# A change to a kernel

A Trainium2 kernel in raw Bass. Each change is traced through the code before it is run; then its result is given, and at the end why.

## The inputs

From the reference program:

~~~python
kernel_name = 'mk_gnn_preln_d1_gnn_r8_4bba0d'
~~~

The reference program's inputs, by name, type and shape:

~~~text
x: float32 [12500, 128]
src: int32 [400000]
dst: int32 [400000]
edge_attr_20: float32 [400000, 20]
edge_weight: float32 [400000]
L0_gnn_W_in2f: float32 [128, 128]
L0_gnn_W_f1: float32 [128, 20]
L0_gnn_b_f1: float32 [128]
L0_gnn_W_f2: float32 [128, 128]
L0_gnn_b_f2: float32 [128]
L0_gnn_W_o1: float32 [128, 128]
L0_gnn_b_o1: float32 [128]
L0_gnn_W_o2: float32 [128, 128]
L0_gnn_b_o2: float32 [128]
~~~

## The kernel

This version passes the check below. Parts that the changes do not touch are left out, as marked.

~~~python
import numpy as np
import concourse.bass as bass
from concourse import mybir
from contextlib import ExitStack
F32, BF16, I32, U16 = mybir.dt.float32, mybir.dt.bfloat16, mybir.dt.int32, mybir.dt.uint16
ALU = mybir.AluOpType
ACT = mybir.ActivationFunctionType
AX = mybir.AxisListType
LANES = 128
TILES_U = 4
UNIT = LANES * TILES_U
UNITS_P = 2
PAIR = UNIT * UNITS_P
TILES_P = TILES_U * UNITS_P
# ... lines 15 to 20 stand in the diff
NODE_G = 4
GROUP = NODE_G * NODE_P
H_TILES = 4
H_GROUP = H_TILES * LANES
# ... lines 25 to 27 left out
H_FROM = 28
# ... lines 29 to 32 left out
SIZES = [112, 112, 112, 112, 112, 80, 60, 40, 28, 16]
# ... lines 34 to 40 left out
BUFS = 3
SEG_LAG = 8
# ... lines 43 to 55 left out
class Count:
    def __init__(self, base, per_iter=0, i=None):
        self.base, self.per_iter, self.i = base, per_iter, i
    def value(self, times=1, plus=0):
        fixed = self.base * times + plus
        return fixed if self.i is None else self.i * (self.per_iter * times) + fixed
    def over(self, ways):
        return Count(self.base // ways, self.per_iter // ways, self.i)
def wait_for(eng, sem, at, times=1, plus=0):
    v = at.value(times, plus)
    if at.i is None and v <= 0:
        return
    eng.wait_ge(sem, v)
def build(nc, n_nodes, n_edges, n_real, F, R, t):
    n_units = n_edges // UNIT
    n_pairs = n_units // UNITS_P
    n_tiles = n_edges // LANES
    rounds = len(SIZES)
    starts = [sum(SIZES[:r]) for r in range(rounds + 1)]
    assert starts[rounds] == n_units and n_units % CHUNK == 0
    chunks = n_units // CHUNK
# ... lines 77 to 79 left out
    assert n_nodes <= n_pad and NODE_P == BUCKETS
# ... lines 81 to 84 left out
    h_full = n_nodes // LANES
    h_rest_rows = n_nodes - h_full * LANES
    assert h_rows >= n_nodes + WINDOW - 1
    x_chunks = [(0, 1), (1, H_AHEAD)] + [(g, min(g + 4, n_h)) for g in range(H_AHEAD, n_h, 4)]
# ... lines 89 to 94 stand in the diff
    fill_rows = CAP - FILLED
    zero_cols = fill_rows // LANES * ROW
    mid_step = CHUNK // 2
    first_item, first_sum = [0], [0]
    items_of = {}
    for r in range(rounds):
        some = TOGETHER[TILES_R[r]]
        per = BUCKETS // some
        for j in range(per):
            at = starts[r + 1] + SEG_LAG + (j * SIZES[r + 1] // per if r + 1 < rounds else j)
            items_of.setdefault(at, []).append((r, j))
        first_item.append(first_item[r] + per)
# ... lines 107 to 112 stand in the diff
    with ctx:
        def sb(name, shape, dt=F32, stack=ctx):
            return stack.enter_context(nc.sbuf_tensor(name, shape, dt))
        def ps(name, shape, dt=F32):
            return ctx.enter_context(nc.psum_tensor(name, shape, dt))
        def sem(name):
            return ctx.enter_context(nc.semaphore(name))
        ident = sb("ident", [LANES, LANES])
        ident_bf = sb("ident_bf", [LANES, LANES], BF16)
        before = sb("before", [LANES, LANES], BF16)
# ... lines 123 to 126 left out
        iota = sb("iota", [LANES, NODE_P])
        seed_row = sb("seed_row", [1, BUFS, BUCKETS])
        lane = sb("lane", [LANES, 1])
        eps = sb("eps", [LANES, 1])
# ... lines 131 to 136 stand in the diff
        bias_f2 = sb("bias_f2", [LANES, F])
        bias_o1 = sb("bias_o1", [F, 1])
        bias_gelu = sb("bias_gelu", [F, 1])
        bias_lin = sb("bias_lin", [F, 1])
        bias_o2 = sb("bias_o2", [NODE_P, F])
        last_row = sb("last_row", [LANES, rounds])
# ... lines 143 to 146 left out
        win_first = sb("win_first", [1, n_pairs], I32)
        win_limit = sb("win_limit", [1, n_pairs])
        win_row = sb("win_row", [LANES, n_pairs])
        win_i = sb("win_i", [LANES, n_pairs], I32)
# ... lines 151 to 156 left out
        src_i = sb("src_i", [LANES, r_tiles], I32)
        quot = sb("quot", [LANES, r_tiles], I32)
        same_l = sb("same_l", [LANES, 2, CHUNK])
        dst_i = sb("dst_i", [CHUNK, UNIT], I32)
# ... lines 161 to 167 stand in the diff
        act1 = sb("act1", [F, 2, UNIT])
        pick = sb("pick", [LANES, 2, UNIT], BF16)
        hg = sb("hg", [LANES, 2, TILES_U, F])
        msg = sb("msg", [LANES, RING, TILES_U, ROW])
# ... lines 172 to 181 left out
        with ExitStack() as ahead_only:
# ... lines 183 to 186 left out
            h_parts = sb("h_parts", [LANES, H_DEEP, H_TILES, PARTS, F], BF16, ahead_only)
        agg = sb("agg", [F, rows_l, NODE_P])
        seg = sb("seg", [LANES, SEGS, SLOT_T, ROW])
        seg_hot = sb("seg_hot", [LANES, SEGS, SLOT_T, NODE_P])
        x_out = sb("x_out", [NODE_P, DEEP, NODE_G, F])
# ... lines 192 to 197 stand in the diff
        p_z = ps("p_z", [LANES, BANK])
        p_w = [ps(f"p_w{v}", [LANES, TILES_U, F]) for v in range(2)]
        p_h = ps("p_h", [LANES, TILES_U, F])
        p_pos = ps("p_pos", [LANES, BANK])
        p_iota = ps("p_iota", [LANES, BANK])
        p_out = [p_z, p_pos]
# ... lines 204 to 216 left out
        s_zrow = sem("s_zrow")
        s_scaled = sem("s_scaled")
        s_red = sem("s_red")
        s_prep = sem("s_prep")
# ... lines 221 to 226 stand in the diff
        s_go = sem("s_go")
        s_e16 = [sem(f"s_e16{q}") for q in range(chunks)]
        s_reach, s_reach_ld = sem("s_reach"), sem("s_reach_ld")
        s_win_row = sem("s_win_row")
# ... lines 231 to 234 left out
        s_attr = [sem(f"s_attr{q}") for q in range(2)]
# ... lines 236 to 239 left out
        s_z, s_gelu, s_smu, s_w, s_pick, s_ph, s_hg, s_msg, s_key = (
            sem(n) for n in ("s_z", "s_gelu", "s_smu", "s_w", "s_pick", "s_ph", "s_hg", "s_msg", "s_key"))
# ... lines 242 to 244 left out
        g_ld, g_win, g_z, g_gelu, g_smu, g_w, g_ph, g_hg, g_msg, g_keyed, g_hot, g_seg, g_agg, g_clear = (
            sem(n) for n in ("g_ld", "g_win", "g_z", "g_gelu", "g_smu", "g_w", "g_ph", "g_hg", "g_msg", "g_keyed", "g_hot",
                             "g_seg", "g_agg", "g_clear"))
# ... lines 248 to 261 left out
        assert last_groups * NODE_G == last_rows
        def peel(rnd):
            return PEEL_FIRST if rnd == 0 else PEEL if rnd < LOOPED else SIZES[rnd] // BODY
        def h_ready(p):
            return min(n_h, H_AHEAD + max(0, p - H_LAND))
        def h_at(st, lag):
            at = st.c - H_FROM - lag
            if st.i is not None or st.rnd > 0 or at < 0 or at % 2:
                return None
            g = H_AHEAD + at // 2
# ... lines 272 to 278 left out
        class Item:
            def __init__(self, rnd, j, i=None, per=0):
                self.rnd, self.tiles, self.some = rnd, TILES_R[rnd], TOGETHER[TILES_R[rnd]]
                self.x = Count(first_item[rnd] + j, per, i)
# ... lines 283 to 286 left out
                self.n = Count(first_sum[rnd] + (j // 2 if pair else j), per // 2, i)
# ... lines 288 to 290 left out
        class Beat:
            def __init__(self, rnd, i, c):
                self.rnd, self.i, self.c = rnd, i, c
            def first(self, back):
                return starts[self.rnd] + self.c - back
            def has(self, back=0):
                return self.i is not None or 0 <= self.first(back) < n_units
            def at(self, back=0):
                return Count(self.first(back), BODY if self.i is not None else 0, self.i)
            def pair(self, back=0):
                return Count(self.first(back) // 2, BODY // 2 if self.i is not None else 0, self.i)
            def rnd_of(self, back=0):
                return self.rnd if self.first(back) >= starts[self.rnd] or self.i is not None else self.rnd - 1
            def opens(self, back=0):
# ... lines 305 to 310 stand in the diff
                return (self.c - back) % 2
            def ring(self, back=0):
                return (self.c - back) % RING
            def items(self, back=0):
                if self.i is None:
                    return [Item(r, j) for r, j in items_of.get(self.first(back), ())]
                return [Item(self.rnd - 1, self.c - SEG_LAG - back, self.i, BODY)] if self.rnd > 0 else []
            def group(self, back=0):
                g = self.first(back) - n_units - SEG_LAG
                return g if self.i is None and 0 <= g < n_groups else None
        def beats(eng, step, tail=True):
            for rnd in range(rounds):
                for c in range(BODY * peel(rnd)):
                    step(Beat(rnd, None, c))
                if peel(rnd) < SIZES[rnd] // BODY:
                    with eng.Fori(peel(rnd), SIZES[rnd] // BODY) as i:
                        for c in range(BODY):
                            step(Beat(rnd, i, c))
            for c in range(SEG_LAG + n_groups + TAIL_MORE if tail else 1):
                step(Beat(rounds, None, c))
# ... lines 331 to 339 left out
        def _(sp):
            def load_x(k):
                lo, hi = (g * H_TILES for g in x_chunks[k])
                if hi <= h_full:
                    sp.dma_start(x_all[:, lo:hi, :], x_view[:, lo:hi, :]).then_inc(s_x[k], 16)
                else:
# ... lines 346 to 352 stand in the diff
            sp.dma_start(bias_f2[:, :], t["biases"][0, 0, :].partition_broadcast(LANES)).then_inc(s_ld, 16)
            sp.dma_start(win_i[:, :], t["dst_first"][0, :].partition_broadcast(LANES)).then_inc(s_firsts, 16)
            sp.dma_start(unit_first[:, :], t["unit_first"]).then_inc(s_firsts, 16)
# ... lines 356 to 365 stand in the diff
                             h_parts[:, g % H_DEEP, :, :, :].rearrange("p n s f -> p n (s f)")).then_inc(s_hst[g % H_DEEP], 16)
            sp.wait_ge(s_pool, 5)
            sp.wait_ge(s_first, 16)
# ... lines 369 to 375 stand in the diff
                sp.sem_inc(s_carry, 1)
                sp.dma_start(ends[:, q, :], ends16[:, bass.ds(p.value() * PAIR, PAIR)].to_broadcast([LANES, PAIR])
                             ).then_inc(s_ends[q], 16)
                first = sp.value_load(win_first[0:1, bass.ds(p.value(), 1)], min_val=0, max_val=n_nodes - 1)
                if p.i is None:
                    ready = h_ready(p.base)
# ... lines 382 to 384 left out
                sp.sem_inc(s_carry, 1)
                sp.dma_start(win[:, q, :], h3[bass.ds(first, WINDOW), :]).then_inc(s_win[q], 16)
            def load_buckets(it):
                if it.x.i is None and it.x.base == first_item[it.rnd]:
# ... lines 389 to 393 left out
                sp.sem_inc(s_carry, 1)
                rows = bucket_rows[it.rnd % BUFS][bass.ds(it.bucket, it.some), 0:it.tiles * LANES, :]
                sp.dma_start(seg[:, it.slot, 0:it.some * it.tiles, :].rearrange("p (l n) f -> p l (n f)", l=it.some),
                             rows.rearrange("l (p n) f -> p l (n f)", n=it.tiles)).then_inc(s_segld[it.slot], 16)
# ... lines 398 to 403 stand in the diff
                    load_buckets(it)
                if st.i is None and st.rnd == chunks and st.c == 0:
                    sp.wait_ge(s_prep, PREPS * chunks)
                    for q in range(chunks):
# ... lines 408 to 410 left out
                if st.i is None and st.rnd == rounds - 2 and st.c % LOADS_EVERY == 0 and st.c // LOADS_EVERY < DEEP:
# ... lines 412 to 414 left out
            def node_loads(g, turn):
                deep, before = g % DEEP, turn * (n_groups // DEEP) + g // DEEP
                sp.wait_ge(s_out[deep], 48 * before)
                rows = slice(g * NODE_G, (g + 1) * NODE_G)
                for lo, hi in lots:
                    sp.dma_start(x_out[lo:hi, deep, :, :], x_rows[lo:hi, rows, :]).then_inc(s_xl[deep], 16)
# ... lines 421 to 424 left out
                for k in range(DEEP):
                    sp.wait_ge(s_out[k], 48 * turns * (n_groups // DEEP))
            beats(sp, step)
            all_stored(1)
# ... lines 429 to 438 stand in the diff
                all_stored(2)
            if_general(sp, everywhere)
# ... lines 441 to 446 stand in the diff
            pool.iota(lane[:, :], pattern=[[0, 1]], base=0, channel_multiplier=1,
                      allow_small_or_imprecise_dtypes=True)
            pool.iota(iota[:, :], pattern=[[1, NODE_P]], base=0, channel_multiplier=0,
                      allow_small_or_imprecise_dtypes=True)
            pool.iota(iota_bf[:, :], pattern=[[1, BUCKETS]], base=0, channel_multiplier=0,
                      allow_small_or_imprecise_dtypes=True)
            pool.iota(win_limit[:, :], pattern=[[H_GROUP, n_pairs]], base=H_GROUP * (H_AHEAD - H_LAND) - WINDOW, channel_multiplier=0,
                      allow_small_or_imprecise_dtypes=True)
            pool.iota(seed_row[:, :, :], pattern=[[buf_rows // SPACE, BUFS], [1, BUCKETS]], base=0, channel_multiplier=0,
# ... lines 456 to 459 left out
            for m in (ident, ident_bf):
                pool.affine_select(out=m[:, :], in_=m[:, :], compare_op=ALU.not_equal, fill=1.0, base=0,
                                   pattern=[[-1, LANES]], channel_multiplier=1).then_inc(s_pool, 1)
            pool.affine_select(out=before[:, :], in_=before[:, :], compare_op=ALU.is_gt, fill=0.0, base=0,
                               pattern=[[1, LANES]], channel_multiplier=-1).then_inc(s_pool2, 1)
            pool.affine_select(out=not_before[:, :], in_=not_before[:, :], compare_op=ALU.is_ge, fill=0.0, base=0,
                               pattern=[[-1, LANES]], channel_multiplier=1).then_inc(s_pool2, 1)
            pool.memset(attr[:, :, :], 1.0).then_inc(s_pool, 1)
            def scatter(n, slot, tiles=TILES_U):
# ... lines 469 to 471 left out
                pool.sem_inc(s_go, 1)
                for k in range(tiles):
                    pool.indirect_dma_start(out=sorted_rows[:, :],
                                            out_offset=bass.IndirectOffsetOnAxis(ap=row_idx[:, slot, k:k + 1], axis=0),
                                            in_=msg[:, slot, k, :], in_offset=None).then_inc(s_scat[slot], 16)
            def step(st):
# ... lines 478 to 484 left out
                if st.has(1):
                    n = st.at(1)
                    scatter(n, st.ring(1), TILES_U if n.i is not None else max(0, min(TILES_U, real_tiles - n.base * TILES_U)))
# ... lines 488 to 495 left out
            def everywhere():
                rows = seg[:, :, :, :].rearrange("p a b c -> p (a b c)").bitcast(BF16)[:, 0:TILES_U * PARTS * F].rearrange(
                    "p (k f) -> p k f", k=TILES_U)
                pool.wait_ge(s_seg, first_item[rounds])
                with pool.Fori(0, n_units) as u:
                    pool.wait_ge(g_ld, u * 32 + 32)
                    pool.sem_inc(s_go, 1)
                    for k in range(TILES_U):
                        pool.indirect_dma_start(out=rows[:, k, :], out_offset=None, in_=h3[:, :],
                                                in_offset=bass.IndirectOffsetOnAxis(ap=g_dst[:, k:k + 1], axis=0),
# ... lines 506 to 510 left out
        def _(act):
# ... lines 512 to 514 left out
            def cast_round(r):
# ... lines 516 to 518 left out
                act.copy(dst_u[:, :], dst_i[:, :]).then_inc(s_cast, 1)
            def store_round(r):
                act.wait_ge(s_cast, r + 1)
                act.dma_start(ends16[0, r * CHUNK * UNIT:(r + 1) * CHUNK * UNIT].rearrange("(p e) -> p e", e=UNIT), dst_u[:, :]
                              ).then_inc(s_e16[r], 16)
            def deviations(lo, hi):
                act.wait_ge(s_ag, hi)
                cols = slice(lo * H_TILES, hi * H_TILES)
                act.activation(rstd[:, cols], mean_var[:, cols, 1], ACT.Sqrt, bias=eps[:, :]).then_inc(s_sqrt, 1)
# ... lines 528 to 536 left out
            def transposed(g):
# ... lines 538 to 540 left out
                act.copy(hT[:, g % 2, :, :], p_seg[0][:, :].rearrange("p (k n) -> p k n", k=H_TILES)).then_inc(s_hTs, 1)
            def first_part(g):
# ... lines 543 to 545 left out
                act.copy(h_parts[:, g % H_DEEP, :, 0, :], p_seg[1][:, :].rearrange("p (k n) -> p k n", k=H_TILES)).then_inc(s_h0, 1)
            def second_part(g):
                act.wait_ge(s_hr, g + 1)
                act.copy(h_parts[:, g % H_DEEP, :, 1, :], h_rest[:, :, :]).then_inc(s_h1, 1)
            def store_h(g):
                act.wait_ge(s_h2, g + 1)
                act.dma_start(h3_view[:, g * H_TILES:(g + 1) * H_TILES, :],
                              h_parts[:, g % H_DEEP, :, :, :].rearrange("p n s f -> p n (s f)")).then_inc(s_hst[g % H_DEEP], 16)
# ... lines 554 to 566 stand in the diff
            transposed(1)
            first_part(0)
            second_part(0)
            transposed(2)
# ... lines 571 to 576 stand in the diff
            act.wait_ge(s_weight, 16)
            def gelu_of(n, v):
                wait_for(act, s_z, n, 1, 1)
                wait_for(act, s_smu, n, 1, -1)
                act.activation(gelu[:, v, :], p_z[:, :], ACT.Gelu, scale=SMU_S).then_inc(s_gelu, 1)
            def keys(n, slot, rnd):
                wait_for(act, s_scat[slot], n.over(RING), 16 * TILES_U)
                act.activation(msg[:, slot, :, F], node_p[:, bass.ds(n.value(TILES_U), TILES_U)], ACT.Copy,
                               bias=float(LANES * (rnd + 1))).then_inc(s_key, 1)
            def weigh(n, v):
                wait_for(act, s_ph, n, 1, 1)
                wait_for(act, s_msg, n, 1, -1)
                for k in range(TILES_U):
                    last = act.activation(hg[:, v, k, :], p_h[:, k, :], ACT.Copy, scale=weight[:, bass.ds(n.value(TILES_U, k), 1)])
                last.then_inc(s_hg, 1)
            def limits(n, slot, rnd):
                wait_for(act, s_idx, n, 1, 1 - RING)
                tiles = bass.ds(n.value(TILES_U), TILES_U)
                act.activation(place_max[:, slot, :], node_l[:, tiles], ACT.Identity, scale=float(SPACE), bias=last_row[:, rnd:rnd + 1])
                act.activation(start_at[:, slot, :], earlier[:, tiles], ACT.Copy).then_inc(s_limit, 1)
            def add_to_bias(n, v):
                if n.i is None and n.base == 0:
                    act.wait_ge(s_bank, 1)
                wait_for(act, s_msg, n, 1, -1)
                act.copy(p_w[v][:, :, :], bias_f2[:, :].unsqueeze(1).to_broadcast([LANES, TILES_U, F])).then_inc(s_bias, 1)
            def step(st):
                if st.has(0):
                    gelu_of(st.at(), st.v())
# ... lines 605 to 622 left out
                if st.has(0) and st.rnd == 0:
                    n = st.c if st.i is None else st.i * BODY + st.c
# ... lines 625 to 627 left out
                if st.has(0) and st.rnd == 1:
                    fill(2, st.c if st.i is None else st.i * BODY + st.c)
# ... lines 630 to 633 left out
                if st.has(1):
                    weigh(st.at(1), st.v(1))
                    keys(st.at(1), st.ring(1), st.rnd_of(1))
                if st.has(0):
                    if st.chunk() is not None:
                        act.wait_ge(s_prep, PREPS * (st.chunk() + 1))
                    if st.rnd == 0 and st.i is None and st.c == 0:
# ... lines 641 to 646 stand in the diff
                    node_stores(st.group(6), 0)
            def hidden_out(g, turn):
                b, n = g % 2, turn * n_groups + g
                act.wait_ge(s_u, n + 1)
# ... lines 651 to 655 left out
            def node_stores(g, turn):
                deep, n = g % DEEP, turn * n_groups + g
                act.wait_ge(s_of, n + 1)
                rows = slice(g * NODE_G, (g + 1) * NODE_G)
                for lo, hi in lots:
                    act.dma_start(out_rows[lo:hi, rows, :], x_out[lo:hi, deep, :, :]).then_inc(s_out[deep], 16)
                if g < last_groups:
                    act.dma_start(out_last[:, rows, :], x_out[full_lanes:full_lanes + 1, deep, :, :]).then_inc(s_out[deep], 16)
                else:
                    act.sem_inc(s_out[deep], 16)
            beats(act, step)
            def everywhere():
                with act.Fori(0, n_units) as u:
                    act.wait_ge(g_z, u + 1)
                    act.activation(gelu[:, 0, :], p_z[:, :], ACT.Gelu, scale=SMU_S).then_inc(g_gelu, 1)
                    act.wait_ge(g_ph, u + 1)
                    for k in range(TILES_U):
                        last = act.activation(hg[:, 0, k, :], p_h[:, k, :], ACT.Copy, scale=weight[:, bass.ds(u * TILES_U + k, 1)])
# ... lines 674 to 681 left out
        def _(dve):
            n_red = [0]
            def link(ins):
                ins.then_inc(s_red, 1)
                n_red[0] += 1
                dve.wait_ge(s_red, n_red[0])
# ... lines 688 to 699 left out
            def node_scale(lo, hi, n):
                dve.wait_ge(s_sqrt, n)
                cols = slice(lo * H_TILES, hi * H_TILES)
                dve.reciprocal(rstd[:, cols], rstd[:, cols]).then_inc(s_rstd, 1)
            def node_shift(lo, hi, n):
                dve.wait_ge(s_rstd, n)
                cols = slice(lo * H_TILES, hi * H_TILES)
                dve.scalar_tensor_tensor(shift[:, cols], mean_var[:, cols, 0], -1.0, rstd[:, cols], ALU.mult, ALU.mult
                                         ).then_inc(s_shift, 1)
            def rest_of_h(g):
# ... lines 710 to 712 left out
                dve.tensor_tensor(h_rest[:, :, :], p_seg[1][:, :].rearrange("p (k n) -> p k n", k=H_TILES),
                                  h_parts[:, g % H_DEEP, :, 0, :], ALU.subtract).then_inc(s_hr, 1)
            def third_part(g):
                dve.wait_ge(s_h1, g + 1)
                dve.tensor_tensor(h_parts[:, g % H_DEEP, :, 2, :], h_rest[:, :, :], h_parts[:, g % H_DEEP, :, 1, :], ALU.subtract).then_inc(s_h2, 1)
            def prepare(r, k):
                cols = slice(r * r_tiles, (r + 1) * r_tiles)
                left = src_i[:, :].bitcast(F32)
                inv = 1.0 / NODE_P
                tile_l = node_l[:, cols].rearrange("p (n k) -> p k n", k=TILES_U)
                tile_e = earlier[:, cols].rearrange("p (n k) -> p k n", k=TILES_U)
# ... lines 724 to 727 left out
                elif k == 1:
                    last = dve.scalar_tensor_tensor(left, quot[:, :], -float(NODE_P), src_i[:, :], ALU.mult, ALU.add)
                elif k == 2:
                    last = dve.tensor_scalar(earlier[:, cols], left, NODE_P - 0.5, None, ALU.is_gt)
                elif k == 3:
                    last = dve.scalar_tensor_tensor(node_l[:, cols], earlier[:, cols], -float(NODE_P), left, ALU.mult, ALU.add)
                elif k == 4:
                    last = dve.tensor_tensor(node_p[:, cols], quot[:, :], earlier[:, cols], ALU.add)
                elif k == 5:
                    dve.memset(tile_e[:, 0, :], 0.0)
                    last = dve.tensor_tensor(tile_e[:, 1, :], tile_l[:, 1, :], tile_l[:, 0, :], ALU.is_equal)
                elif k == 6:
                    dve.tensor_tensor(tile_e[:, 2, :], tile_l[:, 2, :], tile_l[:, 0, :], ALU.is_equal)
                    last = dve.tensor_tensor(same_l[:, 0, :], tile_l[:, 2, :], tile_l[:, 1, :], ALU.is_equal)
                elif k == 7:
                    dve.tensor_tensor(tile_e[:, 2, :], tile_e[:, 2, :], same_l[:, 0, :], ALU.add)
                    last = dve.tensor_tensor(tile_e[:, 3, :], tile_l[:, 3, :], tile_l[:, 0, :], ALU.is_equal)
                elif k == 8:
                    dve.tensor_tensor(same_l[:, 0, :], tile_l[:, 3, :], tile_l[:, 1, :], ALU.is_equal)
                    last = dve.tensor_tensor(same_l[:, 1, :], tile_l[:, 3, :], tile_l[:, 2, :], ALU.is_equal)
                elif k == 9:
                    last = dve.tensor_tensor(tile_e[:, 3, :], tile_e[:, 3, :], same_l[:, 0, :], ALU.add)
                elif k == 10:
                    dve.wait_ge(s_dst, 16 * (r + 1))
                    dve.tensor_tensor(tile_e[:, 3, :], tile_e[:, 3, :], same_l[:, 1, :], ALU.add)
                    last = dve.tensor_scalar(dst_off[:, :], dst_i[:, :], unit_low[:, r:r + 1], (WINDOW - 1) / 2, ALU.subtract, ALU.subtract)
# ... lines 754 to 759 stand in the diff
            dve.memset(eps[:, :], EPS)
            link(dve.memset(seeds[:, :, :], 0.0))
            for b in range(1, BUFS):
                dve.memset(seeds[32:33, b, :], float(b * buf_rows // SPACE))
            dve.wait_ge(s_firsts, 32)
            link(dve.tensor_copy(unit_low[:, :], unit_first[:, :]))
# ... lines 766 to 776 stand in the diff
            dve.tensor_scalar(w_o2[:, :], w_o2[:, :], SMU_W, None, ALU.mult).then_inc(s_scaled, 1)
# ... lines 778 to 783 stand in the diff
            dve.tensor_scalar(win_row[:, :], win_i[:, :], lane[:, :], None, ALU.add).then_inc(s_win_row, 1)
            link(dve.tensor_scalar(seed_row[:, :, :], seed_row[:, :, :], float(SPACE), (CAP + FILLED) / 2, ALU.mult, ALU.add))
            for r in range(rounds):
                last = dve.tensor_scalar(last_row[:, r:r + 1], lane[:, :], float(LANES * TILES_R[r] + r % BUFS * buf_rows), None, ALU.add)
            last.then_inc(s_last, 1)
            dve.wait_ge(s_first, 16)
            link(dve.tensor_scalar(win_limit[:, :], win_limit[:, :], float(H_GROUP * H_AHEAD - WINDOW), None, ALU.max))
            link(dve.tensor_tensor(win_limit[:, :], win_first[:, :], win_limit[:, :], ALU.subtract))
# ... lines 792 to 794 left out
            def smu(n, v):
                wait_for(dve, s_gelu, n, 1, 1)
                wait_for(dve, s_w, n, 1, -1)
                dve.scalar_tensor_tensor(act1[:, v, :], p_z[:, :], SMU_L, gelu[:, v, :], ALU.mult, ALU.add).then_inc(s_smu, 1)
            def pick_target(n, p, q, v):
                wait_for(dve, s_ph, n, 1, -1)
                dve.tensor_scalar(pick[:, v, :], ends[:, q, v * UNIT:(v + 1) * UNIT], win_row[:, bass.ds(p.value(), 1)], None,
                                  ALU.is_equal).then_inc(s_pick, 1)
            def bucket_of(n, slot):
                wait_for(dve, s_rank, n, 1, 2 - RING)
                dve.tensor_tensor(onehot[:, slot, :, :], p_iota[:, 0:BUCKETS].unsqueeze(1).to_broadcast([LANES, TILES_U, BUCKETS]),
                                  node_l[:, bass.ds(n.value(TILES_U), TILES_U)].unsqueeze(2).to_broadcast([LANES, TILES_U, BUCKETS]),
                                  ALU.is_equal).then_inc(s_hot, 1)
            def message(n, v, slot):
                wait_for(dve, s_hg, n, 1, 1)
                wait_for(dve, s_w, n, 1, 1)
                wait_for(dve, s_scat[slot], n.over(RING), 16 * TILES_U)
                dve.tensor_tensor(msg[:, slot, :, 0:F], p_w[v][:, :, :], hg[:, v, :, :], ALU.mult).then_inc(s_msg, 1)
            def places(n, v, slot, half):
# ... lines 814 to 820 left out
                if half:
                    last = dve.scalar_tensor_tensor(counts[:, rounds, :], p_pos[0:1, 0:BUCKETS], float(CAP - FILLED), seed_row[:, 0, :],
                                                    ALU.add, ALU.subtract)
                last.then_inc(s_place, 1)
            def row_numbers(n, v, slot):
                wait_for(dve, s_place, n, 1, 1)
                wait_for(dve, s_scat[slot], n.over(RING), 16 * TILES_U)
                dve.tensor_tensor(row_idx[:, slot, :], place[:, v, :], place_max[:, slot, :], ALU.min).then_inc(s_idx, 1)
            def totals(rnd):
                dve.wait_ge(s_total, rnd + 1)
                if rnd < BUFS:
                    dve.tensor_tensor(counts[:, rnd, :], p_pos[0:1, 0:BUCKETS], seed_row[:, rnd % BUFS, :], ALU.subtract).then_inc(s_count, 1)
                else:
                    dve.scalar_tensor_tensor(counts[:, rnd, :], p_pos[0:1, 0:BUCKETS],
                                             float((CAP + FILLED) // 2 + (CAP - FILLED) // 2 - LANES * TILES_R[rnd]),
                                             seed_row[:, rnd % BUFS, :], ALU.add, ALU.subtract).then_inc(s_count, 1)
            def bucket_hot(it):
                wait_for(dve, s_segld[it.slot], it.x.over(SEGS), 16, 16)
# ... lines 839 to 844 left out
            def gather_sum(it):
                wait_for(dve, s_seg, it.x, 1, 1)
                first = it.bucket - (it.wide - it.some)
                rows = agg[:, bass.ds(first, it.wide), :]
                new = p_seg[it.bank][:, 0:it.wide * NODE_P].rearrange("p (l n) -> p l n", n=NODE_P)
                if it.rnd == 0:
                    dve.tensor_copy(rows, new).then_inc(s_agg, 1)
                else:
                    dve.tensor_tensor(rows, rows, new, ALU.add).then_inc(s_agg, 1)
            def step(st):
                if st.has() and st.v() == 0:
                    wait_for(dve, s_ends[st.q()], st.pair().over(2), 16, 16)
                for it in st.items():
# ... lines 858 to 863 stand in the diff
                    bucket_of(st.at(), st.ring())
                if st.i is None and st.c == 1 and st.rnd >= 1:
                    totals(st.rnd - 1)
                if st.has(1):
                    places(st.at(1), st.v(1), st.ring(1), st.i is None and st.rnd == 0 and st.c == mid_step + 1)
# ... lines 869 to 871 left out
                if st.has(1):
                    row_numbers(st.at(1), st.v(1), st.ring(1))
                    message(st.at(1), st.v(1), st.ring(1))
# ... lines 875 to 888 left out
                if st.i is None and st.rnd == rounds and st.c == 2:
# ... lines 890 to 894 left out
            def check():
                most = (CAP - FILLED) / 2
                dve.wait_ge(s_count, rounds)
# ... lines 898 to 901 left out
                dve.tensor_reduce(reach[:, 3:4], counts[:, rounds, :], axis=AX.X, op=ALU.max, apply_absolute_value=True)
                link(dve.tensor_reduce(reach[:, 4:5], counts[:, BUFS:rounds, :].rearrange("p r l -> p (r l)"), axis=AX.X, op=ALU.max))
                dve.tensor_scalar(reach[:, 0:1], reach[:, 0:1], most, None, ALU.add)
                link(dve.tensor_scalar(reach[:, 1:2], reach[:, 1:2], most + 0.5 - WINDOW / 2, None, ALU.add))
                link(dve.tensor_reduce(reach[:, 5:6], reach[:, 0:5], axis=AX.X, op=ALU.max))
# ... lines 907 to 913 left out
            def output(g, turn):
                b, deep, n = g % 2, g % DEEP, turn * n_groups + g
                dve.wait_ge(s_om, n + 1)
                dve.wait_ge(s_xb, n + 1)
                dve.tensor_tensor(x_out[:, deep, :, :], p_out[b][0:NODE_P, :].rearrange("p (k n) -> p k n", k=NODE_G),
# ... lines 919 to 924 stand in the diff
                    dve.wait_ge(g_gelu, u + 1)
                    dve.scalar_tensor_tensor(act1[:, 0, :], p_z[:, :], SMU_L, gelu[:, 0, :], ALU.mult, ALU.add).then_inc(g_smu, 1)
                    dve.tensor_scalar(g_p1[:, :], node_p[:, bass.ds(u * TILES_U, TILES_U)], 1.0, None, ALU.add)
                    dve.wait_ge(g_w, u + 1)
# ... lines 929 to 931 left out
                    for l in range(BUCKETS):
                        dve.scalar_tensor_tensor(g_key[:, l % 2, :], node_l[:, bass.ds(u * TILES_U, TILES_U)], float(l), g_p1[:, :],
# ... lines 934 to 948 left out
        def _(pe):
# ... lines 950 to 969 left out
            for g in range(1, H_AHEAD):
                first_layer(g)
            pe.wait_ge(s_scaled, 1)
# ... lines 973 to 987 stand in the diff
                for k in range(TILES_U):
                    last = pe.matmul(p_w[v][:, k, :], act1[:, v, k * LANES:(k + 1) * LANES], w_f2[:, :],
                                     start=False, stop=(k == TILES_U - 1), skip_group_check=True)
                last.then_inc(s_w, 1)
            def targets(n, p, q, v):
                if v == 0:
                    wait_for(pe, s_win[q], p.over(2), 16, 16)
                wait_for(pe, s_pick, n, 1, 1)
                wait_for(pe, s_hg, n)
                for k in range(TILES_U):
                    for part in range(PARTS):
                        last = pe.matmul(p_h[:, k, :], pick[:, v, k * LANES:(k + 1) * LANES], win[:, q, part * F:(part + 1) * F],
                                         start=(part == 0), stop=(part == PARTS - 1))
# ... lines 1001 to 1021 left out
            def bucket_sum(it):
                wait_for(pe, s_segld[it.slot], it.x.over(SEGS), 16, 16)
# ... lines 1024 to 1032 left out
            def hidden(g, turn):
                b, n = g % 2, turn * n_groups + g
                if turn == 0:
                    pe.wait_ge(s_agg, first_sum[rounds - 1] + g + 1)
# ... lines 1037 to 1049 left out
            def step(st):
                if st.has():
                    filter1(st.at(), st.pair(), st.q(), st.v())
                for it in st.items(1):
                    bucket_sum(it)
                if st.has(1):
                    rank(st.at(1), st.ring(1), st.rnd_of(1), st.opens(1))
                    targets(st.at(1), st.pair(1), st.q(1), st.v(1))
                    filter2(st.at(1), st.v(1))
# ... lines 1059 to 1062 left out
                if st.i is None and st.rnd == rounds and st.c == 1:
                    pe.wait_ge(s_place, n_units)
                    counted((n_units - 1) % RING, rounds - 1).then_inc(s_total, 1)
# ... lines 1066 to 1069 left out
            beats(pe, step)
            def everywhere():
                rows = seg[:, :, :, :].rearrange("p a b c -> p (a b c)").bitcast(BF16)[:, 0:TILES_U * PARTS * F].rearrange(
                    "p (k f) -> p k f", k=TILES_U)
# ... lines 1074 to 1080 stand in the diff
                            last = pe.matmul(p_h[:, k, :], ident_bf[:, :], rows[:, k, part * F:(part + 1) * F],
                                             start=(part == 0), stop=(part == PARTS - 1))
                    last.then_inc(g_ph, 1)
                    pe.wait_ge(g_smu, u + 1)
# ... lines 1085 to 1096 left out
                pe.wait_ge(g_agg, n_units * BUCKETS)
# ... lines 1098 to 1103 left out
def kernel(**inputs):
    import concourse.bacc as bacc
    from concourse.bass_utils import run_bass_kernel_spmd as run
    x = np.asarray(inputs["x"])
    n_nodes, F = x.shape
    attr = np.asarray(inputs["edge_attr_20"])
    n_edges, R = attr.shape
    padded = -(-n_edges // (CHUNK * UNIT)) * (CHUNK * UNIT)
    def pad(a):
        out = np.zeros((padded,) + a.shape[1:], a.dtype)
        out[:n_edges] = a
        return out
    def col(a):
        return np.ascontiguousarray(a.reshape(-1, LANES).T)
    src, dst = pad(np.asarray(inputs["src"])), pad(np.asarray(inputs["dst"]))
    src[n_edges:] = np.arange(padded - n_edges) % n_nodes
    dst[n_edges:] = dst[n_edges - 1]
    g = {k[len("L0_gnn_"):]: np.asarray(v) for k, v in inputs.items() if k.startswith("L0_gnn_")}
# ... lines 1122 to 1127 stand in the diff
        "src_col": col(src),
        "dst_col": col(dst),
        "weight_col": col(pad(np.asarray(inputs["edge_weight"]))),
        "w_inT": np.ascontiguousarray(g["W_in2f"].T),
        "w_f1T": np.ascontiguousarray(g["W_f1"].T),
        "w_f2T": np.ascontiguousarray(g["W_f2"].T),
        "w_o1T": np.ascontiguousarray(g["W_o1"].T),
        "w_o2T": np.ascontiguousarray(g["W_o2"].T),
        "b_f1": g["b_f1"].reshape(1, F),
        "biases": np.concatenate([g["b_f2"], g["b_o1"], g["b_o2"]]).reshape(1, 3, F),
    }
    nc = bacc.Bacc("TRN2", target_bir_lowering=False, num_devices=1)
    t = {k: nc.dram_tensor(f"in_{k}", a.shape, mybir.dt.from_np(a.dtype), kind="ExternalInput").ap()
         for k, a in arrays.items()}
    t["out"] = nc.dram_tensor("out", (n_nodes, F), F32, kind="ExternalOutput").ap()
    build(nc, n_nodes, padded, n_edges, F, R, t)
    r = run(nc, [{f"in_{k}": a for k, a in arrays.items()}], core_ids=[0])
    return r.results[0]["out"]
~~~

## The check

Each version is built for the chip and then run in the instruction-level simulator with its race detector on. The run must end, and the outputs must be finite and agree with the reference within bounds. A version can fail by a data race, a semaphore race, a deadlock, NaN or inf, wrong values, a read of memory that it has not written, or a refusal by the build. The simulator fills memory that was never written with NaN and refuses most reads of bytes that still belong to an earlier tile. The race detector takes semaphore waits and drains, with what follows from them, as order. Queue order serves between TensorE's matmuls and transposes, except in the row-tile case below; on another engine it does not order a compute instruction's write after an earlier compute instruction's read, whatever the distance. It also counts as data races, when nothing orders them, two engines on one PSUM bank and 32-partition quadrant, reads included; two matmuls from different row tiles of one tiling mode into one bank and quadrant; and two Pool instructions in which different Q7 cores both read or both write the same 16 partitions, the cores being counted from each operand's start partition. A wait on an engine's compute instruction covers its earlier compute instructions. Most reads of SBUF or PSUM bytes last written under another tensor's name are refused, padding included.

## Change 1, to the kernel above

~~~diff
--- before.py
+++ after.py
@@ -15,6 +15,8 @@
 BODY = 4
 DEEP = 7
 PARTS = 3
+QUAD = 4
+LEAD = 2
 WINDOW = LANES
 BANK = 512
 NODE_P = 112
@@ -89,6 +91,9 @@
     chunk_of = [next(k for k, (lo, hi) in enumerate(x_chunks) if lo <= g < hi) for g in range(n_h)]
     r_tiles = CHUNK * TILES_U
     real_tiles = -(-n_real // LANES)
+    n_quads = n_units // QUAD
+    assert n_units % QUAD == 0 and 2 * PARTS * R + PARTS <= LANES
+    split_rows = QUAD * R
     PREPS = 12
     ROW = F + 1
     buf_rows = BUCKETS * SPACE
@@ -107,6 +112,7 @@
         first_sum.append(first_sum[r] + (per // 2 if some == 1 else per))
     h3 = nc.dram_tensor("h3", [h_rows, PARTS * F], BF16, kind="Internal")
     ends16 = nc.dram_tensor("ends16", [1, n_edges], U16, kind="Internal")
+    attr3 = nc.dram_tensor("attr3", [n_pairs * PARTS * R, PAIR], BF16, kind="Internal")
     reach_dram = nc.dram_tensor("reach_dram", [chunks, CHUNK], F32, kind="Internal")
     sorted_rows = nc.dram_tensor("sorted_rows", [BUFS * buf_rows, ROW], F32, kind="Internal")
     ctx = ExitStack()
@@ -131,6 +137,10 @@
         zero_rows = sb("zero_rows", [LANES, zero_cols])
         w_in = sb("w_in", [F, F])
         w_f1 = sb("w_f1", [LANES, F])
+        w_rest = sb("w_rest", [R + 1, F])
+        w_part = sb("w_part", [R + 1, PARTS, F], BF16)
+        w_z = sb("w_z", [LANES, F], BF16)
+        w_z3 = sb("w_z3", [LANES // 2, F], BF16)
         w_f2 = sb("w_f2", [F, F])
         w_o1 = sb("w_o1", [F, F])
         w_o2 = sb("w_o2", [F, F])
@@ -161,7 +171,10 @@
         dst_u = sb("dst_u", [CHUNK, UNIT], U16)
         dst_off = sb("dst_off", [CHUNK, UNIT])
         counts = sb("counts", [1, rounds + 1, BUCKETS])
-        attr = sb("attr", [LANES, 2, PAIR])
+        attr = sb("attr", [LANES, 2, PAIR], BF16)
+        raw = sb("raw", [split_rows, UNIT])
+        rest = sb("rest", [split_rows, UNIT])
+        part = sb("part", [split_rows, PARTS, UNIT], BF16)
         ends = sb("ends", [LANES, 2, PAIR], U16)
         win = sb("win", [LANES, 2, PARTS * F], BF16)
         gelu = sb("gelu", [F, 2, UNIT])
@@ -192,6 +205,7 @@
         hid_gelu = gelu[:, :, 0:GROUP]
         hid = act1[:, :, 0:GROUP]
         hid_lin = hg[:, :, :, :].rearrange("p b k f -> p b (k f)")[:, :, 0:GROUP]
+        g_attr = gelu[:, 1, :]
         g_dst = sb("g_dst", [LANES, TILES_U], I32)
         g_p1 = sb("g_p1", [LANES, TILES_U])
         g_key = sb("g_key", [LANES, 2, TILES_U])
@@ -221,6 +235,10 @@
         s_cast = sem("s_cast")
         s_bank, s_bias = sem("s_bank"), sem("s_bias")
         s_limit, s_last = sem("s_limit"), sem("s_last")
+        s_raw, s_part1, s_rest, s_part2, s_part3, s_w3 = (
+            sem(n) for n in ("s_raw", "s_part1", "s_rest", "s_part2", "s_part3", "s_w3"))
+        s_written = sem("s_written")
+        s_wz, s_wpart, s_wzero = sem("s_wz"), sem("s_wpart"), sem("s_wzero")
         s_st, s_ag, s_sqrt, s_rstd, s_shift = sem("s_st"), sem("s_ag"), sem("s_sqrt"), sem("s_rstd"), sem("s_shift")
         s_carry_a = sem("s_carry_a")
         s_carry = sem("s_carry")
@@ -305,6 +323,11 @@
                 return self.i is None and self.has(back) and self.first(back) in starts
             def chunk(self, back=0):
                 return self.first(back) // CHUNK if self.i is None and self.has(back) and self.first(back) % CHUNK == 0 else None
+            def quad(self, phase, back=0):
+                if self.c % QUAD != phase or self.rnd >= rounds:
+                    return None
+                at = Count((starts[self.rnd] + self.c) // QUAD + LEAD - back, BODY // QUAD if self.i is not None else 0, self.i)
+                return at if self.i is not None or at.base + back < n_quads else None
             def q(self, back=0):
                 return (self.c - back) // 2 % 2
             def v(self, back=0):
@@ -346,7 +369,19 @@
                     sp.wait_ge(s_xpad, 1)
                     sp.dma_start(x_all[:, lo:h_full, :], x_view[:, lo:h_full, :]).then_inc(s_x[k], 16)
                     sp.dma_start(x_all[0:h_rest_rows, h_full, :], t["x"][h_full * LANES:n_nodes, :]).then_inc(s_x[k], 16)
+            def load_raw(q):
+                wait_for(sp, s_rest, q)
+                sp.sem_inc(s_carry, 1)
+                sp.dma_start(raw[:, :], t["attr_quad"][bass.ds(q.value() * split_rows, split_rows), :]).then_inc(s_raw, 16)
+            def store_parts(q):
+                wait_for(sp, s_part3, q, 1, 1)
+                sp.sem_inc(s_carry, 1)
+                for k in range(QUAD):
+                    rows = attr3[bass.ds(q.value(QUAD // UNITS_P * PARTS * R, k // UNITS_P * PARTS * R), PARTS * R),
+                                 k % UNITS_P * UNIT:(k % UNITS_P + 1) * UNIT]
+                    sp.dma_start(rows.rearrange("(a r) e -> r a e", r=R), part[k * R:(k + 1) * R, :, :]).then_inc(s_written, 16)
             load_x(0)
+            load_raw(Count(0))
             sp.dma_start(win_first[:, :], t["dst_first"]).then_inc(s_first, 16)
             sp.dma_start(w_in[:, :], t["w_inT"]).then_inc(s_ld, 16)
             load_x(1)
@@ -356,10 +391,19 @@
             sp.wait_ge(s_pool, 1)
             sp.dma_start(w_f1[0:R, :], t["w_f1T"]).then_inc(s_ld, 16)
             sp.dma_start(w_f1[R:R + 1, :], t["b_f1"]).then_inc(s_ld, 16)
+            load_raw(Count(1))
             for dst, src in ((w_f2[:, :], t["w_f2T"]), (w_o1[:, :], t["w_o1T"]), (w_o2[:, :], t["w_o2T"]),
                              (bias_o1[:, :], t["biases"][0, 1, :].unsqueeze(1)),
                              (bias_o2[:, :], t["biases"][0, 2, :].partition_broadcast(NODE_P))):
                 sp.dma_start(dst, src).then_inc(s_ld, 16)
+            sp.wait_ge(s_wpart, 1)
+            sp.wait_ge(s_wzero, 1)
+            for k in range(2 * PARTS):
+                sp.dma_start(w_z[k * R:(k + 1) * R, :], w_part[0:R, k // PARTS, :]).then_inc(s_wz, 16)
+            for k in range(PARTS):
+                sp.dma_start(w_z3[k * R:(k + 1) * R, :], w_part[0:R, 2, :]).then_inc(s_wz, 16)
+                sp.dma_start(w_z[2 * PARTS * R + k:2 * PARTS * R + k + 1, :], w_part[R:R + 1, k, :]).then_inc(s_wz, 16)
+            store_parts(Count(0))
             for g in range(H_AHEAD):
                 sp.wait_ge(s_h2, g + 1)
                 sp.dma_start(h3_view[:, g * H_TILES:(g + 1) * H_TILES, :],
@@ -369,7 +413,14 @@
             def load_pair(p, q):
                 wait_for(sp, s_z, p, 2, -2)
                 sp.sem_inc(s_carry, 1)
-                sp.dma_start(attr[0:R, q, :], t["attrT"][:, bass.ds(p.value() * PAIR, PAIR)]).then_inc(s_attr[q], 16)
+                if p.i is None and p.base % 2 == 0:
+                    sp.wait_ge(s_written, 16 * QUAD * (p.base // 2 + 1))
+                elif p.i is not None and p.base % 2 == 0:
+                    wait_for(sp, s_written, p.over(2), 16 * QUAD, 16 * QUAD)
+                    sp.sem_inc(s_carry, 1)
+                for twin in range(2):
+                    sp.dma_start(attr[twin * PARTS * R:(twin + 1) * PARTS * R, q, :],
+                                 attr3[bass.ds(p.value(PARTS * R), PARTS * R), :]).then_inc(s_attr[q], 16)
                 if p.i is None and 2 * p.base % CHUNK == 0:
                     sp.wait_ge(s_e16[2 * p.base // CHUNK], 16)
                 wait_for(sp, s_pick, p, 2, -2)
@@ -398,6 +449,11 @@
             def step(st):
                 if st.has() and st.v() == 0:
                     load_pair(st.pair(), st.q())
+                if st.quad(1) is not None:
+                    store_parts(st.quad(1, 1))
+                    load_raw(st.quad(1))
+                if st.i is None and st.rnd == rounds and st.c == 1:
+                    store_parts(Count(n_quads - 1))
                 if st.rnd == 0 and st.i is None and st.c % 2 and st.c // 2 + 2 < len(x_chunks):
                     load_x(st.c // 2 + 2)
                 for it in st.items(-1):
@@ -429,10 +485,11 @@
             def everywhere():
                 sp.wait_ge(s_z, n_units)
                 sp.wait_ge(s_ph, n_units)
+                sp.wait_ge(g_clear, 1)
                 with sp.Fori(0, n_units) as u:
                     sp.wait_ge(g_msg, u)
                     sp.sem_inc(s_carry, 1)
-                    sp.dma_start(attr[0:R, 0, 0:UNIT], t["attrT"][:, bass.ds(u * UNIT, UNIT)]).then_inc(g_ld, 16)
+                    sp.dma_start(g_attr[0:R, :], t["attrT"][:, bass.ds(u * UNIT, UNIT)]).then_inc(g_ld, 16)
                     sp.dma_start(g_dst[:, :], t["dst_col"][:, bass.ds(u * TILES_U, TILES_U)]).then_inc(g_ld, 16)
                 for g in range(n_groups):
                     node_loads(g, 1)
@@ -441,6 +498,8 @@
         @block.gpsimd
         def _(pool):
             pool.memset(w_f1[:, :], 0.0).then_inc(s_pool, 1)
+            pool.memset(w_z[:, :], 0.0)
+            pool.memset(w_z3[:, :], 0.0).then_inc(s_wzero, 1)
             pool.memset(before[:, :], 1.0)
             pool.memset(not_before[:, :], 1.0)
             pool.memset(step_rows[:, :], float(SPACE))
@@ -554,13 +613,22 @@
             def fill(b, bucket):
                 rows = sorted_rows[bass.ds(b * buf_rows + bucket * SPACE + FILLED, fill_rows), :]
                 act.dma_start(rows.rearrange("(p n) f -> p (n f)", p=LANES), zero_rows[:, :]).then_inc(s_zero[b], 16)
+            def part_one(q):
+                wait_for(act, s_raw, q, 16, 16)
+                wait_for(act, s_written, q, 16 * QUAD)
+                act.copy(part[:, 0, :], raw[:, :]).then_inc(s_part1, 1)
+            def part_two(q):
+                wait_for(act, s_rest, q, 1, 1)
+                act.copy(part[:, 1, :], rest[:, :]).then_inc(s_part2, 1)
             load_round(0)
             act.dma_start(weight[:, 0:r_tiles], t["weight_col"][:, 0:r_tiles]).then_inc(s_weight, 16)
             cast_round(0)
             store_round(0)
             act.dma_start(weight[:, r_tiles:n_tiles], t["weight_col"][:, r_tiles:n_tiles]).then_inc(s_weights, 16)
+            part_one(Count(0))
             deviations(0, H_AHEAD)
             normalize(0)
+            part_two(Count(0))
             normalize(1)
             transposed(0)
             normalize(2)
@@ -571,6 +639,8 @@
             for g in range(1, H_AHEAD):
                 first_part(g)
                 second_part(g)
+            part_one(Count(1))
+            part_two(Count(1))
             act.wait_ge(s_prep, PREPS)
             load_round(1)
             act.wait_ge(s_zrow, 1)
@@ -641,6 +711,10 @@
                         act.wait_ge(s_last, 1)
                     limits(st.at(), st.ring(), st.rnd)
                     add_to_bias(st.at(), st.v())
+                if st.quad(0) is not None:
+                    part_one(st.quad(0))
+                if st.quad(1) is not None:
+                    part_two(st.quad(1))
                 if st.group(2) is not None:
                     hidden_out(st.group(2), 0)
                 if st.group(6) is not None:
@@ -754,6 +828,13 @@
                 else:
                     last = dve.tensor_reduce(unit_reach[:, r:r + 1], dst_off[:, :], axis=AX.X, op=ALU.max, apply_absolute_value=True)
                 last.then_inc(s_prep, 1)
+            def part_rest(q):
+                wait_for(dve, s_part1, q, 1, 1)
+                wait_for(dve, s_part3, q)
+                dve.tensor_tensor(rest[:, :], raw[:, :], part[:, 0, :], ALU.subtract).then_inc(s_rest, 1)
+            def part_three(q):
+                wait_for(dve, s_part2, q, 1, 1)
+                dve.tensor_tensor(part[:, 2, :], rest[:, :], part[:, 1, :], ALU.subtract).then_inc(s_part3, 1)
             dve.memset(zero_rows[:, :], 0.0).then_inc(s_zrow, 1)
             dve.memset(x_all[h_rest_rows // 32 * 32:, h_full, :], 0.0)
             dve.memset(x_all[:, h_full + 1:, :], 0.0).then_inc(s_xpad, 1)
@@ -766,11 +847,19 @@
             for g in range(H_AHEAD):
                 node_stats(g)
                 node_moments(g)
+            part_rest(Count(0))
             node_scale(0, H_AHEAD, 1)
             node_shift(0, H_AHEAD, 1)
             for k in range(PREPS):
                 prepare(0, k)
             dve.wait_ge(s_ld, 16 * N_LD)
+            part_three(Count(0))
+            dve.tensor_copy(w_rest[:, :], w_f1[0:R + 1, :]).then_inc(s_w3, 1)
+            dve.wait_ge(s_w3, 1)
+            for k in range(PARTS - 1):
+                link(dve.tensor_copy(w_part[:, k, :], w_rest[:, :]))
+                link(dve.tensor_tensor(w_rest[:, :], w_rest[:, :], w_part[:, k, :], ALU.subtract))
+            dve.tensor_copy(w_part[:, PARTS - 1, :], w_rest[:, :]).then_inc(s_wpart, 1)
             dve.tensor_scalar(bias_gelu[:, :], bias_o1[:, :], SMU_S, None, ALU.mult)
             dve.tensor_scalar(bias_lin[:, :], bias_o1[:, :], SMU_L, None, ALU.mult)
             dve.tensor_scalar(w_f2[:, :], w_f2[:, :], SMU_W, None, ALU.mult)
@@ -778,6 +867,8 @@
             for g in range(H_AHEAD):
                 rest_of_h(g)
                 third_part(g)
+            part_rest(Count(1))
+            part_three(Count(1))
             dve.wait_ge(s_pool, 4)
             dve.tensor_copy(p_iota[:, 0:NODE_P], iota[:, :]).then_inc(s_iota, 1)
             dve.tensor_copy(seeds[0:1, :, :], iota_bf[0:1, :].unsqueeze(1).to_broadcast([1, BUFS, BUCKETS])).then_inc(s_seeds, 1)
@@ -858,6 +949,10 @@
                     bucket_hot(it)
                 if st.chunk() is not None:
                     dve.wait_ge(s_prep, PREPS * (st.chunk() + 1))
+                if st.quad(1) is not None:
+                    part_rest(st.quad(1))
+                if st.quad(2) is not None:
+                    part_three(st.quad(2))
                 if st.has():
                     smu(st.at(), st.v())
                     pick_target(st.at(), st.pair(), st.q(), st.v())
@@ -919,6 +1014,7 @@
                                   x_out[:, deep, :, :], ALU.add).then_inc(s_of, 1)
             beats(dve, step)
             def everywhere():
+                dve.memset(g_attr[:, :], 1.0)
                 dve.memset(agg[:, :, :], 0.0).then_inc(g_clear, 1)
                 dve.wait_ge(g_clear, 1)
                 with dve.Fori(0, n_units) as u:
@@ -973,15 +1069,18 @@
             pe.wait_ge(s_pool2, 2)
             pe.wait_ge(s_seeds, 1)
             pe.wait_ge(s_pool, 5)
+            pe.wait_ge(s_wz, 16 * 4 * PARTS)
             for v in range(2):
                 for k in range(TILES_U):
                     last = pe.matmul(p_w[v][:, k, :], ident[:, :], bias_f2[:, :], start=(k == 0), stop=(k == TILES_U - 1))
             last.then_inc(s_bank, 1)
             def filter1(n, p, q, v):
                 if v == 0:
-                    wait_for(pe, s_attr[q], p.over(2), 16, 16)
+                    wait_for(pe, s_attr[q], p.over(2), 32, 32)
                 wait_for(pe, s_smu, n)
-                pe.matmul(p_z[:, :], w_f1[:, :], attr[:, q, v * UNIT:(v + 1) * UNIT], start=True, stop=True).then_inc(s_z, 1)
+                cols = slice(v * UNIT, (v + 1) * UNIT)
+                pe.matmul(p_z[:, :], w_z[:, :], attr[:, q, cols], start=True, stop=False)
+                pe.matmul(p_z[:, :], w_z3[:, :], attr[0:LANES // 2, q, cols], start=False, stop=True).then_inc(s_z, 1)
             def filter2(n, v):
                 wait_for(pe, s_smu, n, 1, 1)
                 wait_for(pe, s_bias, n, 1, 1)
@@ -1074,7 +1173,7 @@
                 pe.wait_ge(g_clear, 1)
                 with pe.Fori(0, n_units) as u:
                     pe.wait_ge(g_ld, u * 32 + 32)
-                    pe.matmul(p_z[:, :], w_f1[:, :], attr[:, 0, 0:UNIT], start=True, stop=True).then_inc(g_z, 1)
+                    pe.matmul(p_z[:, :], w_f1[:, :], g_attr[:, :], start=True, stop=True).then_inc(g_z, 1)
                     pe.wait_ge(g_win, u * (16 * TILES_U) + 16 * TILES_U)
                     for k in range(TILES_U):
                         for part in range(PARTS):
@@ -1122,6 +1221,7 @@
     arrays = {
         "x": np.ascontiguousarray(x),
         "attrT": np.ascontiguousarray(pad(attr).T),
+        "attr_quad": np.ascontiguousarray(pad(attr).reshape(-1, UNIT, R).transpose(0, 2, 1)).reshape(-1, UNIT),
         "dst_unit": dst.reshape(-1, UNIT),
         "dst_first": np.ascontiguousarray(dst[::PAIR].reshape(1, -1)),
         "unit_first": np.ascontiguousarray(np.repeat(dst[::PAIR], UNITS_P).reshape(-1, CHUNK).T),
~~~

### Trace

1. The diff, in order:
   - Constants QUAD=4 and LEAD=2, `n_quads`, `split_rows`; DRAM `attr3`.
   - SBUF `w_rest`, `w_part`, `w_z`, `w_z3`, `raw`, `rest`, `part`; `attr` becomes BF16; `g_attr` is a view of `gelu`.
   - Semaphores `s_raw`, `s_part1`, `s_rest`, `s_part2`, `s_part3`, `s_w3`, `s_written`, `s_wz`, `s_wpart`, `s_wzero`.
   - `Beat.quad`.
   - SP: `load_raw`, `store_parts`, weight-block copies, `load_pair` from `attr3`, three new calls in `step`, fallback load into `g_attr`.
   - Pool: memsets of `w_z`, `w_z3`.
   - ACT: `part_one`, `part_two`, in prologue and step.
   - DVE: `part_rest`, `part_three`, weight split, `g_attr` memset.
   - PE: `s_wz` wait, 32 per pair on `s_attr`, two matmuls into `p_z`; fallback matmul on `g_attr`.
   - Host: `attr_quad`.

2. Weights. The input name `edge_attr_20` suggests R=20; then 2*3*20+3=123 fits in 128. `w_z` rows 0-59 hold weight part 0 three times, rows 60-119 part 1, rows 120-122 the bias parts; rows 123-127 stay zero from Pool's memset. `w_z3` rows 0-59 hold part 2, rows 60-63 zero. The DMAs number 6+3+3=12, giving 192, and PE waits `16 * 4 * PARTS`=192. SP waits `s_wpart` and `s_wzero` first, and the in-place split of `w_rest` is linked at each step. All nine products of parts are formed, so precision holds.

3. `attr`. Both twins receive 60 rows each; rows 120-127 keep the memset 1.0, and SP waits `s_pool` 5 before any pair load. Bias rows thus multiply by one. Each pair adds 32 to `s_attr[q]`, matching the PE wait 32*(p//2)+32. Reuse of slot q is held by `wait_for(sp, s_z, p, 2, -2)`. Both matmuls on `p_z` are legal bf16 with 512 columns; the first carries start, the second does not. They begin at row 0, in a 128-row and a 64-row form, so they are not two different row tiles of one mode.

4. Layout. `attr_quad` row is u*20+r; quad q is rows 80q to 80q+79, so partition k*20+r is unit 4q+k. `store_parts` puts it at `attr3` row 120q + 60*(k//2) + 20a + r, columns 512*(k%2). Pair p reads rows 60p to 60p+59. Pair 2q and 2q+1 agree.

5. Can the buffers of the split race? `load_raw(q)` waits `s_rest`>=q, so `raw` was read by `part_rest(q-1)`, which followed `part_one(q-1)`. `part_one(q)` waits `s_written`>=64q, so all stores of `part` ended. `part_rest(q)` waits `s_part3`>=q, and `part_three(q-1)` itself waited for `part_two(q-1)`. `rest` and `part` are ordered. `s_written` cannot mix two quads, because quad q+1 cannot be stored before `part_one(q+1)` saw 64(q+1). That suspicion closes.

6. Prologue. SP issues `load_raw(Count(0))`; ACT `part_one(Count(0))`; DVE `part_rest(Count(0))` after the moments; `s_rest`=1 releases SP's `load_raw(Count(1))`, before which x chunks 0 and 1 and both `s_firsts` loads were issued. The last printed `s_ld` loads follow, so DVE can reach `part_three(Count(0))` once the parameters land; ACT's `part_two(Count(0))` needs only `s_rest`. SP then stores quad 0 (`s_written`=64), which ACT's `part_one(Count(1))` needs. No cycle is visible.

7. First and middle trips of the beats. Let a beat have global number 4t+c. At phase 1 `st.quad(1)` has base t+2 and `st.quad(1, 1)` has t+1. So at beat 1 SP stores quad 1 and loads raw 2. Pair 2 at beat 4 waits 64*2=128: quads 0 and 1, both issued. At t=50: beat 201 stores quad 51; beat 204 loads pair 102, waiting 64*52. Quads 0 to 51 are 52 quads, so it is met. In looped beats `p.over(2)` has per-iteration 1 and gives the same count. ACT at beat 4t runs `part_one(t+2)`, needing raw t+2 and store t+1, both issued by SP at beat 4t+1; SP's pair load at 4t needs only s_z>=4t-2. The steady state moves.

8. Last trips. SIZES sums to 560+80+60+40+28+16=784=`n_units`, so `n_quads`=196, the last index 195. starts[9]=768. The rule in `quad` for peeled beats is `at.base + back < n_quads`:
   - Beat 773 (c=5, t=193): `st.quad(1)` base 195, allowed. Store quad 194, load raw 195.
   - Beat 777 (c=9, t=194): `st.quad(1)` base 196, 196<196 is false, so None. Nothing is stored.
   - Beat 780 (c=12): `load_pair(390)`.

   Is quad 195 stored by then? Its store is `if st.i is None and st.rnd == rounds and st.c == 1: store_parts(Count(n_quads - 1))`, which belongs to round 10, beat 785.

9. The wait in `load_pair` for base 390: `sp.wait_ge(s_written, 16 * QUAD * (p.base // 2 + 1))` = 64*196 = 12544. Issued stores are quads 0 to 194, that is 195*64 = 12480. `s_written` is incremented only in `store_parts`, and only SP calls it. SP stands at beat 780 in its own stream and cannot reach beat 785. Does SP load pairs early, in some other beat? The call is `load_pair(st.pair(), st.q())` with back 0, so no lead. Does another engine supply quad 195? None has a store into `attr3`. The count stays 64 short for ever.

10. The value of LOOPED is in a left-out line. If round 9 is fully peeled, as the tail store implies, step 9 applies exactly. If it were looped, `quad` would return a count past the last quad, and `load_raw` would address beyond `attr_quad`, also a fault.

11. Remaining places. The fallback loads `g_attr` after `g_clear`, which follows the memset to 1.0; the fp32 `w_f1` meets fp32 `g_attr`. Added SBUF is about 9 KiB per partition (`raw`, `rest` 2 KiB each, `part` 3 KiB, small weights), offset by 4 KiB saved in `attr`, so growth is small. Pool memsets are ordinary.

12. Weighing: the buffers, layout and ordinary beats hold. The missing 64 on `s_written` at pair 390 is met on every schedule: SP blocks, PE waits for `s_attr[1 or 0]`, and the other engines starve behind it. The forecast is a hang near the end of the last round.

Verdict before the run: it deadlocks (chance of passing: 4 in 100).

### Result

The version deadlocked.

~~~text
DeadlockException: Deadlock detected!
simulate(): machine quiescent with 5 timeline(s) still parked — deadlock:
  Core 0: SP waits for an instruction of its own.
  The program has branches, so an instruction said to be still to come may never run.
  Core 0: SP is stuck at I-7395 (DMACopy, kernel.py:422): s_written (Sem138) is 12480 and must be >= 12544. SP I-7474 (DMACopy, kernel.py:382) would add 16, but comes 42 instructions after this wait, on the same engine; 3 more instructions would add to it.
  Core 0: DVE is stuck at I-33511 (EventSemaphore, just before kernel.py:932): s_ends0 (Sem174) is 3120 and must be >= 3136. SP I-7399 (DMACopy, kernel.py:428) would add 16, but comes 3 instructions after I-7395, where SP is stuck.
  Core 0: PE is stuck at I-50858 (EventSemaphore, just before kernel.py:1082): s_attr0 (Sem172) is 6240 and must be >= 6272. SP I-7395 (DMACopy, kernel.py:422) would add 16, but SP is stuck at it; 1 more instruction would add to it.
  Core 0: ACT is stuck at I-21985 (EventSemaphore, just before kernel.py:651): s_z (Sem186) is 780 and must be >= 781. PE I-50860 (Matmult, kernel.py:1083) would add 1, but comes 2 instructions after I-50858, where PE is stuck; 3 more instructions would add to it.
  Core 0: PL is stuck at I-13836 (EventSemaphore, just before kernel.py:533): s_idx (Sem198) is 779 and must be >= 780. DVE I-33534 (TensorTensor, kernel.py:919) would add 1, but comes 19 instructions after I-33511, where DVE is stuck; 4 more instructions would add to it.
~~~

## Trying a fix

Steps 8 and 9 found it: SP holds at `s_written` 12480 of 12544, and its remaining stores come 42 instructions later, in the tail. The repair must issue quad 195's store at beat 777, so `quad` has to bound the shifted index and the store needs its own guard.

~~~diff
--- before.py
+++ after.py
@@ -328,5 +328,5 @@
                     return None
                 at = Count((starts[self.rnd] + self.c) // QUAD + LEAD - back, BODY // QUAD if self.i is not None else 0, self.i)
-                return at if self.i is not None or at.base + back < n_quads else None
+                return at if self.i is not None or at.base < n_quads else None
             def q(self, back=0):
                 return (self.c - back) // 2 % 2
@@ -450,9 +450,8 @@
                 if st.has() and st.v() == 0:
                     load_pair(st.pair(), st.q())
+                if st.quad(1, 1) is not None:
+                    store_parts(st.quad(1, 1))
                 if st.quad(1) is not None:
-                    store_parts(st.quad(1, 1))
                     load_raw(st.quad(1))
-                if st.i is None and st.rnd == rounds and st.c == 1:
-                    store_parts(Count(n_quads - 1))
                 if st.rnd == 0 and st.i is None and st.c % 2 and st.c // 2 + 2 < len(x_chunks):
                     load_x(st.c // 2 + 2)
~~~

At beat 777 `st.quad(1, 1)` now has base 195, so SP stores the last quad, and `s_written` can reach 12544 before pair 390. Its wait on `s_part3` is fed by DVE's beat 774. At beat 781 the base is 196 and nothing is stored; removing the tail store avoids a second one. Calls with back 0 keep their bound. The remaining risk is a fault in the output phase, or a wrong value, that the hang hid. Chance of passing: 88 in 100.

The patched version passed the check.

The run confirms that the build and the check accept the patched version, which was not run on a chip. It does not show either hunk sufficient by itself, since both ran together. Beat 777 is not the only place for the store, as "must" in the try says: a later place on SP before the `s_written` wait of pair 390 would serve too, and a guard of another form could put it there. The patch cures the fault: SP posts the last 64 of `s_written` before the wait that counts them. It keeps the whole of the split and its overlap, and the printed lines show no other place to mend.

## Why change 1 failed

An engine that issues in order cannot pass a wait that counts an increment which it issues itself further on. The code sets this: `s_written` rises in `store_parts`, on SP. Before the change, `load_pair` filled `attr` from the input `attrT`, so that load waited for no store of the kernel.

On a chip (not run) SP would also hang: the Trainium skill's page on DMA says a semaphore wait happens on the issuing sequencer before dispatch.

The trace in hindsight. The forecast was right, and by the true cause. Steps 8 and 9 decided it.
Step 7 is false in "needs only s_z>=4t-2": the pair load at beat 4t also waits for `s_written` ≥ 64(t+1) and `s_pick` ≥ 4t-2.
Step 10 rested on the left-out LOOPED. The result settles it for the beat that matters: a loop over beat 777 would have issued quad 195's store there.
Step 12 left "s_attr[1 or 0]" open; it is `s_attr0`. R = 20 in step 2 was inferred from an input name. The patched version passed.

To carry over. When a change adds a software-pipelined store behind a guard, evaluate the guard for the last index of each stage separately, and compare the beat of the final store with the beat of the first wait that needs it on the same engine.
